# A change to a kernel

A Trainium2 kernel in raw Bass. Each change is traced through the code before it is run; then its result is given, and at the end why.

## The inputs

From the reference program:

~~~python
kernel_name = 'mk_lm_tower_d1_tok_ids256_r4_ca94a4'
~~~

The reference program's inputs, by name, type and shape:

~~~text
x: int32 [2, 1024]
L0_tok_embedding: float32 [32000, 64]
L0_tok_gates: float32 [32000]
L0_attn_ln_g: float32 [64]
L0_attn_ln_b: float32 [64]
L0_attn_w1: float32 [64, 64]
L0_attn_b1: float32 [64]
L0_attn_w2: float32 [64, 64]
L0_attn_b2: float32 [64]
L0_attn_w3: float32 [64, 64]
L0_attn_b3: float32 [64]
L0_attn_down_w: float32 [64, 128]
L0_attn_down_b: float32 [64]
L0_attn_hconv_w: float32 [64, 64, 3]
L0_attn_hconv_b: float32 [64]
L0_attn_f_inproj: float32 [2, 256, 64]
L0_attn_f_convw: float32 [2, 128, 4]
L0_attn_f_convb: float32 [2, 128]
L0_attn_f_xproj: float32 [2, 36, 128]
L0_attn_f_dtw: float32 [2, 128, 4]
L0_attn_f_dtb: float32 [2, 128]
L0_attn_f_Alog: float32 [2, 128, 16]
L0_attn_f_D: float32 [2, 128]
L0_attn_f_outw: float32 [2, 64, 128]
L0_attn_f_rms: float32 [2, 64]
L0_attn_b_inproj: float32 [2, 256, 64]
L0_attn_b_convw: float32 [2, 128, 4]
L0_attn_b_convb: float32 [2, 128]
L0_attn_b_xproj: float32 [2, 36, 128]
L0_attn_b_dtw: float32 [2, 128, 4]
L0_attn_b_dtb: float32 [2, 128]
L0_attn_b_Alog: float32 [2, 128, 16]
L0_attn_b_D: float32 [2, 128]
L0_attn_b_outw: float32 [2, 64, 128]
L0_attn_b_rms: float32 [2, 64]
L0_ffn_gate_w: float32 [64, 64]
L0_ffn_lattice_weights: float32 [64, 64, 64]
L0_ffn_out_w: float32 [64, 64]
L0_ffn_out_b: float32 [64]
L0_ffn_ln_g: float32 [64]
L0_ffn_ln_b: float32 [64]
~~~

## The kernel

This version passes the check below. Parts that the changes do not touch are left out, as marked.

~~~python
from contextlib import ExitStack
import concourse.bass as bass
from concourse import mybir
F32 = mybir.dt.float32
F32R = mybir.dt.float32r
I32 = mybir.dt.int32
U32 = mybir.dt.uint32
ALU = mybir.AluOpType
ACT = mybir.ActivationFunctionType
AX_X = mybir.AxisListType.X
P = 128
V, D = 32000, 64
NB, T = 2, 1024
J = T // P
NC = NB * J
HALF = NC // 2 * D
DI, NS, TAPS, RANK = 128, 16, 4, 4
GR = P // NS
NG = DI // GR
H = 512
BLOCKS = 4
STEPS = 2 * NG
E, TOPK = 64, 6
ES, DS = 16, 8
NE, ND = E // ES, D // DS
NZ = NB * NE * ND
EPS = 1e-5
GATE_L = 1e9
BIG = 3.0e38
LOG_MOST = 80.0
WX, WZ, CW, XB, XC, X4, DTW = 0, 128, 256, 512, 640, 768, 896
RMS, CONVB, DTB, WPACK = 1024, 1025, 1026, 1027
RES = NG + 1
IDN, SUM, ONE, IOTA, CEPS, C1, CPACK = 0, 128, 256, 384, 448, 449, 450
SEL, SELE, SPACK = 0, 1024, 1536
W1, W2, W3, DOWN, GATEW, OUTW, HCONV = 0, 64, 128, 192, 256, 320, 384
LNG, LNB, B1, HB, MPACK = 576, 577, 578, 579, 580
R_B2, R_DOWNB, R_LNG, R_LNB, R_B3, R_OUTB, R_FG, R_FB = range(8)
DA_RING, U_RING, DTA_RING, HC_RING, H_RING = 2, 3, 8, 8, 8
AHEAD = 4
LEAD = {5: 1, 6: 2, 7: 2, 8: 1, 15: 1, 16: 2, 17: 2, 18: 1}
CUT = 9
CLOSE = 7
PER_BLOCK = 25
ARENA = 34000
ZRING = 6
END = 12
OPEN, OPEN_LAG = 18, 6
OPEN_AT, OPEN_LATE = {11: 12, 15: 13, 16: 14, 18: 15}, {5: 16, 6: 17}
K_BC_SLOT = 23
K_XI, K_Z, K_DT, K_DP, K_MS, K_BC = range(6)
def group_of(k):
    return (k % 4) * 4 + k // 4
def step_no(unit, s):
    return 2 * STEPS * unit[0] + STEPS * unit[1] + s
def unit_no(unit):
    return 2 * unit[0] + unit[1]
def prep_no(unit, kind, k=0):
    i, b = unit
    if kind == K_MS:
        if isinstance(i, int) and unit == (0, 0):
            return k + 1
        i, b = (i, 0) if b else (i - 1, 1)
    first = 0 if b else 1
    at = {K_XI: 2 * k, K_Z: 2 * k + 1, K_DT: 4, K_DP: 4 + first + k, K_MS: 6 + first + k,
          K_BC: 8 + first + k}[kind]
    if isinstance(i, int) and (i, b) == (BLOCKS - 1, 1) and kind == K_BC:
        at -= 2
    return 2 + PER_BLOCK * i + 13 * b + at + 1
def x_at(i, b):
    return (NB * (i % 2) + b) * T
def x_no(slot, b, half):
    return 4 * slot + 2 * b + half + 1
def factor_steps(cur, nxt, s):
    def until(x):
        return x + AHEAD + LEAD.get(x, 0)
    first = until(s - 1) + 1 if s > -AHEAD else 0
    return [(u, t % STEPS) for t in range(first, until(s) + 1) for u in ((cur if t < STEPS else nxt),) if u is not None]
def run_slots(loop, slot, prepare, normalise, opening, close):
    for k in range(OPEN):
        opening(0, k)
        if k >= OPEN_LAG:
            opening(1, k - OPEN_LAG)
    for s in range(CUT, STEPS):
        normalise((0, 0), s)
        if s in OPEN_AT:
            opening(1, OPEN_AT[s])
    for s in range(STEPS):
        prepare((0, 0), s)
        if s in OPEN_LATE:
            opening(1, OPEN_LATE[s])
        if s == K_BC_SLOT - 1:
            for m in range(CUT, STEPS):
                normalise((0, 1), m)
    for s in range(-AHEAD, CUT):
        slot((0, 0), None, (0, 1), s)
        if s >= 0:
            prepare((0, 1), s)
    def rest_of_block(i, last):
        for s in range(CUT, STEPS):
            slot((i, 0), None, (i, 1), s)
            prepare((i, 1), s)
            if not last:
                normalise((i + 1, 0), s)
        for s in range(STEPS):
            slot((i, 1), (i, 0), None if last else (i + 1, 0), s)
            if not last:
                prepare((i + 1, 0), s)
                if s >= CUT:
                    normalise((i + 1, 1), s)
            elif s >= CLOSE:
                close(0, s - CLOSE)
        for s in range(CUT):
            slot(None if last else (i + 1, 0), (i, 1), None if last else (i + 1, 1), s)
            if not last:
                prepare((i + 1, 1), s)
            else:
                close(0, s + STEPS - CLOSE)
    with loop(0, BLOCKS - 1) as i:
        rest_of_block(i, False)
    rest_of_block(BLOCKS - 1, True)
def tower_kernel(nc, ids, table, wpack, outw, res, consts, spack, mpack, rows, lattice, out):
    with ExitStack() as ctx:
        def sb(name, shape, dt=F32):
            return ctx.enter_context(nc.sbuf_tensor(name, shape, dt))
        def sem(name):
            return ctx.enter_context(nc.semaphore(name))
# ... lines 128 to 130 left out
        bank = [ctx.enter_context(nc.psum_tensor(f"bank{i}", [P, H], F32)) for i in range(8)]
        da_bank, u_bank, y_bank, p_bank = bank[0:2], bank[2:5], bank[5:7], bank[7]
        cst = sb("cst", [P, CPACK])
        mix = sb("mix", [P, MPACK])
# ... lines 135 to 157 left out
        def cut(n):
            place[0] += n
            assert place[0] <= 45600
            return arena[:, place[0] - n:place[0]]
        xs = cut(2 * NB * T)
        after_xs = place[0]
        xn2 = cut(T + 4)
        scr_a, scr_b, scr_c, scr_r = cut(T), cut(T), cut(T), cut(T)
        dl, uu = cut(T), cut(T)
        xi, sz, brep, crep = [cut(T)], [cut(T)], [cut(T)], [cut(T)]
# ... lines 168 to 178 left out
        feat_t, x1p = cut(NB * T), cut(NB * (T + 2))
# ... lines 180 to 193 left out
        def tiles(ap, w=D):
            return ap.rearrange("p (c d) -> p c d", d=w)
        def stat(n):
            return small[:, n * NC:(n + 1) * NC]
        def tok_of(b):
            return tiles(tok, D + 1)[:, b * J:(b + 1) * J, :]
        def row_of(n, tiles_=NC):
            return row[:, n * D:(n + 1) * D].unsqueeze(1).to_broadcast([P, tiles_, D])
        def stat_of(b, n):
            return small[:, n * NC + b * J:n * NC + (b + 1) * J]
        def of_tile(ap):
            return ap.unsqueeze(2).to_broadcast([P, J, D])
        def halves(ap):
            return [ap[:, 0:HALF], ap[:, HALF:2 * HALF]]
# ... lines 208 to 212 left out
        idx_step, hard_step = sem("idx_step"), sem("hard_step")
        gathered = [sem(f"gathered{b}") for b in range(NB)]
        tanh_done, h_done = sem("tanh_done"), sem("h_done")
        ln_step, ln_square, ln_rstd, ln_log = ([sem(f"{n}{b}") for b in range(NB)]
                                               for n in ("ln_step", "ln_square", "ln_rstd", "ln_log"))
        xl_turned, xl_kept, x1_made, x1_kept = sem("xl_turned"), sem("xl_kept"), sem("x1_made"), sem("x1_kept")
        x1_zero, x2_made, x2_kept, conv_made = sem("x1_zero"), sem("x2_made"), sem("x2_kept"), sem("conv_made")
        a_capped, a_exp, a_neg, a_copied, a_fetched, xn_zero = sem("a_capped"), sem("a_exp"), sem("a_neg"), sem("a_copied"), sem("a_fetched"), sem("xn_zero")
        x_ready, x_squared, r_ready = sem("x_ready"), sem("x_squared"), sem("r_ready")
        xn_ready, w_scaled, xi_ready, z_ready = sem("xn_ready"), sem("w_scaled"), sem("xi_ready"), sem("z_ready")
        prep_mm, prep_read = sem("prep_mm"), sem("prep_read")
        dt_abs, dt_exp, dt_log, dt_made, u_made, hi_made, lo_made = (sem(n) for n in (
            "dt_abs", "dt_exp", "dt_log", "dt_made", "u_made", "hi_made", "lo_made"))
# ... lines 226 to 238 left out
        NZB = NZ // NB
        CLOSING = {0: (0, 1), 2: (2, 3), 3: (4, 5), 4: (6, 7), 8: (8, 9), 9: (10, 11), 10: (12,), 11: (13,),
                   13: (14, 15, 17), 15: (18, 19), 19: (20, 21), 20: (22,), 23: (23, 24), 25: (25,), 26: (26, 27),
                   28: (28, 29, 30), 29: (31,), 31: (32,)}
        ENDING = {1: (0, 1), 2: (3,), 4: (4, 5, 6), 6: (7, 8), 10: (9,), 11: (10, 11)}
# ... lines 244 to 263 left out
        SPREAD_AT = {0: [(0, 0), (0, NE), (0, NE + 1), (0, NE + 2)], 5: [], 6: [(0, 1)], 14: [(0, 2)], 21: [(0, 3)],
# ... lines 265 to 269 left out
        SPREADS = [part for m in sorted(SPREAD_AT) for part in SPREAD_AT[m]]
        REP_BANKS = 5
        def factors(m):
            b, n = divmod(m, NZB)
            ei, di = divmod(n, ND)
            after = max(SPREADS.index((b, NE + di)), SPREADS.index((b, ei))) + 1
            return xrep[di], srep[ei], 2 * after
        def products_until(eng, m):
            if sum(k < m for k in dve_z):
                eng.wait_ge(z_dve, sum(k < m for k in dve_z))
            if sum(k < m for k in pool_z):
                eng.wait_ge(z_pool, sum(k < m for k in pool_z))
        def second_bank(b, k):
            return bank[5] if b or k > 16 else bank[6]
        block = ctx.enter_context(nc.Block())
        @block.sync
        def _(sp):
            sp.dma_start(idx_i[:, :], ids.rearrange("b (p j) -> p b j", j=J)).then_inc(ids_in, 16)
            sp.dma_start(cst[:, :], consts).then_inc(cst_in, 16)
            sp.dma_start(mix[:, :], mpack).then_inc(mix_in, 16)
            sp.dma_start(row[:, :], rows).then_inc(row_in, 16)
            sp.dma_start(reside[:, :], res).then_inc(res_in, 16)
            sp.dma_start(sel_raw, spack).then_inc(sel_in, 16)
            sp.dma_start(wraw[:, :], wpack[0:P, :]).then_inc(w_in, 16)
            sp.dma_start(out_w[:, :], outw[0:P, :]).then_inc(outw_in, 16)
            def shift(unit):
                sp.wait_ge(xn_ready, unit_no(unit) + 1)
                sp.dma_start(xn2[D:2 * D, 2:2 + T], xn2[0:D, 3:3 + T]).then_inc(shifted, 16)
            def stack_up(unit, which):
                for k, (part, made, moved) in enumerate(((hi, hi_made, hi_moved), (lo, lo_made, lo_moved))):
                    sp.wait_ge(made, 2 * unit_no(unit) + which + 1)
                    for side in range(2):
                        cols = slice((2 * which + side) * T, (2 * which + side + 1) * T)
                        sp.dma_start(stack[unit[1]][k * D:(k + 1) * D, cols].bitcast(F32),
                                     part[side * D:(side + 1) * D, :].bitcast(F32)).then_inc(moved, 16)
            def moves(unit, after):
                stack_up(unit, 0)
                stack_up(unit, 1)
                if after is not None:
                    shift(after)
            shift((0, 0))
            moves((0, 0), (0, 1))
            with sp.Fori(0, BLOCKS - 1) as i:
                moves((i, 1), (i + 1, 0))
                sp.wait_ge(prep_read, prep_no((i, 1), K_BC, 3))
                sp.dma_start(wraw[:, :], wpack[bass.ds(i * P + P, P), :]).then_inc(w_in, 16)
                moves((i + 1, 0), (i + 1, 1))
                sp.wait_ge(out_mm, 4 * i + 4)
                sp.dma_start(out_w[:, :], outw[bass.ds(i * P + P, P), :]).then_inc(outw_in, 16)
            moves((BLOCKS - 1, 1), None)
            sp.wait_ge(lo_moved, 64 * 2 * BLOCKS)
            sp.wait_ge(hi_moved, 64 * 2 * BLOCKS)
            sp.wait_ge(prep_read, prep_no((BLOCKS - 1, 1), K_BC, 3))
            sp.wait_ge(yz_done, 4 * BLOCKS - 2)
            sp.dma_start(lat, lattice).then_inc(lat_in, 16)
            for b in range(NB):
                sp.wait_ge(out_ready, b + 1)
                sp.dma_start(out[b].rearrange("(p j) d -> p (j d)", j=J), c_mean[b]).then_inc(stored, 16)
            sp.wait_ge(stored, 32)
        @block.gpsimd
        def _(pool):
            pool.wait_ge(idx_step, 5)
            for c in range(NC):
                nc.gpsimd.indirect_dma_start(
                    tok[:, c * (D + 1):(c + 1) * (D + 1)], None, table[:, :],
                    bass.IndirectOffsetOnAxis(ap=idx_u[:, c:c + 1], axis=0)).then_inc(gathered[c // J], 16)
            def slot(cur, prev, nxt, s):
                unit, t = (cur, s - 1) if s >= 1 else (prev, STEPS - 1)
                if s < 0 or unit is None:
                    return
                b, half = unit[1], t // NG
                n = step_no(unit, t)
                pool.wait_ge(scan_done, n + 1)
                if not (isinstance(n, int) and n < HC_RING):
                    pool.wait_ge(hc_summed, n + 1 - HC_RING)
                nc.gpsimd.tensor_tensor(hcr[t % HC_RING], hst[t % H_RING], crep[b][:, half * H:(half + 1) * H],
                                        ALU.mult).then_inc(hc_done, 1)
            def normalise(unit, s):
                i, b = unit
                w = unit_no(unit)
                if s == 23:
                    pool.wait_ge(r_ready, w + 1)
                    if not isinstance(i, int) or w > 0:
                        last = (i, 0) if b else (i - 1, 1)
                        pool.wait_ge(prep_read, prep_no(last, K_Z, 1))
                    nc.gpsimd.tensor_tensor(xn2[0:D, 3:3 + T], xs[0:D, bass.ds(x_at(i, b), T)],
                                            scr_r[0:D, :], ALU.mult).then_inc(xn_ready, 1)
            def prepare(unit, s):
                b, w = unit[1], unit_no(unit)
                if s == 18:
                    pool.wait_ge(dt_log, w + 1)
                    nc.gpsimd.tensor_tensor(dl, dl, scr_c, ALU.add).then_inc(dt_made, 1)
                if s == 20:
                    pool.wait_ge(dt_made, w + 1)
                    nc.gpsimd.tensor_tensor(uu, dl, xi[b], ALU.mult).then_inc(u_made, 1)
            run_slots(pool.Fori, slot, prepare, normalise, lambda b, k: None, lambda b, k: None)
            for m in pool_z:
                x, scores, after = factors(m)
                pool.wait_ge(rep_kept, after)
                if m >= ZRING:
                    pool.wait_ge(z_used, m + 1 - ZRING)
                nc.gpsimd.tensor_tensor(zring[m % ZRING], x, scores, ALU.mult).then_inc(z_pool, 1)
        @block.scalar
        def _(act):
            eps, one = cst[:, CEPS:CEPS + 1], cst[:, C1:C1 + 1]
            def deviation(n, b):
                act.wait_ge(ln_step[b], 5 * n + 4)
                nc.scalar.activation(stat_of(b, 1), stat_of(b, 0), ACT.Ln, bias=eps, scale=1.0 / D) \
                    .then_inc(ln_log[b], 1)
                act.wait_ge(ln_log[b], n + 1)
                nc.scalar.activation(stat_of(b, 2), stat_of(b, 1), ACT.Exp, scale=-0.5).then_inc(ln_rstd[b], 1)
            def square(n, b, src, sq):
                act.wait_ge(ln_step[b], 5 * n + 3)
                nc.scalar.activation(sq, src, ACT.Square).then_inc(ln_square[b], 1)
# ... lines 384 to 390 left out
            nc.scalar.copy(a_cur[:, :], neg_a[:, 0:NG]).then_inc(a_copied, 1)
            def opening(b, k):
                if k == 0:
                    act.wait_ge(gathered[b], 16 * J)
                    nc.scalar.activation(stat_of(b, 3), tok_of(b)[:, :, D], ACT.Tanh).then_inc(tanh_done, 1)
                if k in (3, 8):
                    square((k - 3) // 5, b, o_a[b], o_b[b])
                if k in (5, 10):
                    deviation((k - 5) // 5, b)
                if k == 13:
                    for half in range(2):
                        q = 2 * b + half
                        act.wait_ge(xl_turned, q + 1)
                        nc.scalar.activation(feat_t[0:D, q * H:(q + 1) * H], bank[half][0:D, :], ACT.Identity,
                                             bias=mix[0:D, LNB:LNB + 1], scale=mix[0:D, LNG:LNG + 1]) \
                            .then_inc(xl_kept, 1)
                if k == 15:
                    x1_v = x1p[0:D, b * (T + 2) + 1:b * (T + 2) + 1 + T].rearrange("p (t j) -> p j t", j=J)
                    for half in range(2):
                        act.wait_ge(x1_made, 2 * b + half + 1)
                        nc.scalar.activation(x1_v[:, 4 * half:4 * half + 4, :],
                                             bank[2 + half][0:D, :].rearrange("p (j t) -> p j t", j=4),
                                             ACT.Identity, bias=mix[0:D, B1:B1 + 1]).then_inc(x1_kept, 1)
            def normalise(unit, s):
                i, b = unit
                w = unit_no(unit)
                if s == 10:
                    act.wait_ge(x_ready, x_no(i, b, 1))
                    if not isinstance(i, int) or w > 0:
                        act.wait_ge(xn_ready, w)
                    nc.scalar.activation(scr_r[0:D, :], xs[0:D, bass.ds(x_at(i, b), T)], ACT.Square) \
                        .then_inc(x_squared, 1)
                if s == 17:
                    for half, src in enumerate((p_bank, y_bank[1])):
                        act.wait_ge(prep_mm, prep_no(unit, K_MS, half))
                        nc.scalar.activation(scr_r[0:D, half * H:(half + 1) * H], src[0:D, :], ACT.Ln,
                                             bias=eps[0:D, :]).then_inc(prep_read, 1)
                    act.wait_ge(prep_read, prep_no(unit, K_MS, 1))
                    nc.scalar.activation(scr_r[0:D, :], scr_r[0:D, :], ACT.Exp, scale=-0.5).then_inc(r_ready, 1)
            def prepare(unit, s):
                i, b = unit
                w = unit_no(unit)
                later = not (isinstance(i, int) and w < 2)
                if s == 2:
                    act.wait_ge(prep_mm, prep_no(unit, K_XI, 0))
                    nc.scalar.activation(xi[b][:, 0:H], p_bank[:, :], ACT.Identity,
                                         bias=wraw[:, CONVB:CONVB + 1]).then_inc(prep_read, 1)
                if s == 3:
                    act.wait_ge(prep_mm, prep_no(unit, K_Z, 0))
                    nc.scalar.copy(sz[b][:, 0:H], y_bank[0][:, :]).then_inc(prep_read, 1)
                if s == 5:
                    if later:
                        act.wait_ge(yz_done, 2 * w - 2)
                    act.wait_ge(prep_mm, prep_no(unit, K_XI, 1))
                    nc.scalar.activation(xi[b][:, H:2 * H], p_bank[:, :], ACT.Identity,
                                         bias=wraw[:, CONVB:CONVB + 1]).then_inc(prep_read, 1)
                    act.wait_ge(prep_mm, prep_no(unit, K_Z, 1))
                    nc.scalar.copy(sz[b][:, H:2 * H], y_bank[0][:, :]).then_inc(prep_read, 1)
                if s == 7:
                    if b == 0:
                        act.wait_ge(prep_mm, prep_no(unit, K_DT))
                        nc.scalar.copy(w_dt[:, :], p_bank[:, 0:DI]).then_inc(prep_read, 1)
                    act.wait_ge(prep_read, prep_no(unit, K_Z, 1))
                    nc.scalar.activation(xi[b], xi[b], ACT.Silu).then_inc(xi_ready, 1)
                    nc.scalar.activation(sz[b], sz[b], ACT.Silu).then_inc(z_ready, 1)
                if s == 8 and b == 0 and not isinstance(i, int):
                    nc.scalar.copy(a_next[:, :], neg_a[:, bass.ds(i * NG, NG)]).then_inc(a_fetched, 1)
                if s in (12, 13):
                    half = s - 12
                    src = (p_bank, y_bank[1])[half]
                    act.wait_ge(prep_mm, prep_no(unit, K_DP, half))
                    nc.scalar.activation(scr_a[:, half * H:(half + 1) * H], src[:, :], ACT.Abs,
                                         bias=wraw[:, DTB:DTB + 1]).then_inc(dt_abs, 1)
                    nc.scalar.activation(dl[:, half * H:(half + 1) * H], src[:, :], ACT.Relu,
                                         bias=wraw[:, DTB:DTB + 1]).then_inc(prep_read, 1)
                if s == 14:
                    act.wait_ge(dt_abs, 2 * w + 2)
                    nc.scalar.activation(scr_b[:, :], scr_a[:, :], ACT.Exp, scale=-1.0).then_inc(dt_exp, 1)
                if s == 17:
                    act.wait_ge(dt_exp, w + 1)
                    nc.scalar.activation(scr_c[:, :], scr_b[:, :], ACT.Ln, bias=one).then_inc(dt_log, 1)
                if s in (21, 25):
                    k = (s - 21) // 4
                    act.wait_ge(u_made if k else dt_made, w + 1)
                    if k or not (isinstance(i, int) and w == 0):
                        act.wait_ge(hi_moved, 64 * w + 32 * k)
                        act.wait_ge(lo_made, 2 * w + k)
                    nc.scalar.copy(hi[:, :], uu if k else dl).then_inc(hi_made, 1)
                if s in (24, 26):
                    half = (s - 24) // 2
                    for k, (dst, src) in enumerate(((brep[b], p_bank), (crep[b], y_bank[0]))):
                        act.wait_ge(prep_mm, prep_no(unit, K_BC, 2 * half + k))
                        nc.scalar.copy(dst[:, half * H:(half + 1) * H], src[:, :]).then_inc(prep_read, 1)
# ... lines 484 to 498 left out
            def slot(cur, prev, nxt, s):
                for unit, t in factor_steps(cur, nxt, s):
                    factor(unit, t)
# ... lines 502 to 532 left out
            def end(b, k):
                if k == 1:
                    act.wait_ge(z_used, NZB * (b + 1))
                    nc.scalar.copy(c_feat[b][:, 0:H], bank[6 + b][:, :]).then_inc(lat_kept, 1)
                if k == 6:
                    square(4, b, c_a[b], c_b[b])
                if k == 8:
                    deviation(4, b)
# ... lines 541 to 559 left out
        def _(dve):
            def centre(n, b, src, cen):
                nc.vector.tensor_reduce(stat_of(b, 4), tiles(src), AX_X, ALU.add).then_inc(ln_step[b], 1)
                dve.wait_ge(ln_step[b], 5 * n + 1)
                nc.vector.tensor_scalar(stat_of(b, 5), stat_of(b, 4), -1.0 / D, None, ALU.mult).then_inc(ln_step[b], 1)
                dve.wait_ge(ln_step[b], 5 * n + 2)
                nc.vector.tensor_tensor(tiles(cen), tiles(src), of_tile(stat_of(b, 5)), ALU.add).then_inc(ln_step[b], 1)
            def sum_squares(n, b, sq):
                dve.wait_ge(ln_square[b], n + 1)
                nc.vector.tensor_reduce(stat_of(b, 0), tiles(sq), AX_X, ALU.add).then_inc(ln_step[b], 1)
            def scale(n, b, cen, dst):
                dve.wait_ge(ln_rstd[b], n + 1)
                nc.vector.tensor_tensor(tiles(dst), tiles(cen), of_tile(stat_of(b, 2)), ALU.mult).then_inc(ln_step[b], 1)
# ... lines 573 to 581 left out
            nc.vector.tensor_copy(idx_u[:, :], idx_g[:, :]).then_inc(idx_step, 1)
            nc.vector.memset(xn2[:, :], 0.0).then_inc(xn_zero, 1)
            nc.vector.memset(x1p[:, :], 0.0).then_inc(x1_zero, 1)
            dve.wait_ge(res_in, 16)
            nc.vector.tensor_scalar(alog[:, :].rearrange("p (i g) -> p i g", g=NG),
                                    reside[:, :].rearrange("p (i g) -> p i g", g=RES)[:, :, 0:NG],
                                    LOG_MOST, None, ALU.min).then_inc(a_capped, 1)
            dve.wait_ge(a_exp, 1)
            nc.vector.tensor_scalar(neg_a[:, :], alog[:, :], -1.0, None, ALU.mult).then_inc(a_neg, 1)
            def opening(b, k):
                mine = slice(b * J * D, (b + 1) * J * D)
                g, whole, k0 = tok_of(b)[:, :, D], whole_i[:, b * J:(b + 1) * J], 9 * b
                if k == 0:
# ... lines 595 to 608 left out
                    nc.vector.scalar_tensor_tensor(stat_of(b, 7), stat_of(b, 6), 0.0, stat_of(b, 6), ALU.is_lt,
                                                   ALU.add).then_inc(hard_step, 1)
                    dve.wait_ge(hard_step, k0 + 6)
                    dve.wait_ge(tanh_done, b + 1)
                    nc.vector.scalar_tensor_tensor(stat_of(b, 8), stat_of(b, 7), 1.0 / GATE_L, stat_of(b, 3),
                                                   ALU.mult, ALU.mult).then_inc(hard_step, 1)
                    dve.wait_ge(cst_in, 16)
                    nc.vector.tensor_tensor(tiles(o_a[b]), cst[:, IOTA:IOTA + D].unsqueeze(1).to_broadcast([P, J, D]),
# ... lines 617 to 631 left out
                if k == 7:
                    dve.wait_ge(ln_step[b], 5)
                    centre(1, b, hn[:, mine], o_a[b])
                if k == 11:
                    scale(1, b, o_a[b], o_b[b])
                if k == 15:
                    dve.wait_ge(row_in, 16)
                    dve.wait_ge(x2_made, b + 1)
                    nc.vector.tensor_tensor(tiles(x2[:, mine]), tiles(bank[4][:, :]), row_of(R_B2, J), ALU.add) \
                        .then_inc(x2_kept, 1)
                if k == 17:
                    for half in range(2):
                        q = 2 * b + half
                        dve.wait_ge(conv_made, q + 1)
                        nc.vector.tensor_scalar(xs[0:D, q * H:(q + 1) * H], bank[half][0:D, :],
                                                mix[0:D, HB:HB + 1], None, ALU.add).then_inc(x_ready, 1)
                    dve.wait_ge(x_ready, 2 * b + 2)
                    back = nc.vector.tensor_copy(xs[0:D, (NB + b) * T:(NB + b + 1) * T],
# ... lines 650 to 652 left out
            def prepare(unit, s):
                i, b = unit
                w = unit_no(unit)
                if s == 0 and b == 0:
                    dve.wait_ge(w_in, 16 * i + 16)
                    nc.vector.scalar_tensor_tensor(
                        w_xi[:, :].rearrange("p (a d) -> p a d", a=2),
                        wraw[:, WX:WX + DI].unsqueeze(1).to_broadcast([P, 2, DI]), wraw[:, RMS:RMS + 1],
                        wraw[:, CW:CW + 2 * DI].rearrange("p (a d) -> p a d", a=2), ALU.mult, ALU.mult)
                    nc.vector.tensor_scalar(w_z[:, :], wraw[0:D, WZ:WZ + DI], wraw[0:D, RMS:RMS + 1], None,
                                            ALU.mult).then_inc(w_scaled, 1)
                if s in (22, 26):
                    k = (s - 22) // 4
                    dve.wait_ge(hi_made, 2 * w + k + 1)
                    if k or not (isinstance(i, int) and w == 0):
                        dve.wait_ge(lo_moved, 64 * w + 32 * k)
                    nc.vector.tensor_tensor(lo[:, :], uu if k else dl, hi[:, :].bitcast(F32), ALU.subtract) \
                        .then_inc(lo_made, 1)
            def finish(unit, half):
                i, b = unit
                cols = slice(half * H, (half + 1) * H)
                n = 2 * unit_no(unit) + half
                dve.wait_ge(hc_summed, step_no(unit, NG * (half + 1)))
                if half == 0:
                    dve.wait_ge(z_ready, unit_no(unit) + 1)
                nc.vector.scalar_tensor_tensor(yz[half], xi[b][:, cols],
                                               reside[:, bass.ds(i * RES + NG, 1)], y_bank[half][:, :],
                                               ALU.mult, ALU.add).then_inc(yd_done, 1)
                dve.wait_ge(yd_done, n + 1)
                nc.vector.tensor_tensor(yz[half], yz[half], sz[b][:, cols], ALU.mult).then_inc(yz_done, 1)
            def add_out(unit, half):
                i, b = unit
                dve.wait_ge(out_mm, 2 * unit_no(unit) + half + 1)
                nc.vector.tensor_tensor(xs[0:D, bass.ds(x_at(i, b) + half * H, H)],
                                        xs[0:D, bass.ds(x_at(i, b) + half * H, H)], y_bank[half][0:D, :],
                                        ALU.add).then_inc(x_ready, 1)
            def scan(unit, t):
                half, k = divmod(t, NG)
# ... lines 691 to 693 left out
                if half == 1:
                    initial = last_h[:, k:k + 1]
                    dve.wait_ge(last_saved, 4 * unit_no(unit) + k // 4 + 1)
                else:
                    initial = 0.0
                dve.wait_ge(bx_done, n + 1)
                dve.wait_ge(dta_ready, n + 1)
                nc.vector.tensor_tensor_scan(hst[t % H_RING], dta[t % DTA_RING], u_bank[t % U_RING][:, :], initial,
                                             ALU.mult, ALU.add).then_inc(scan_done, 1)
            def slot(cur, prev, nxt, s):
                if s < 0:
                    return
                if cur is not None:
                    n = step_no(cur, s)
                    half = s // NG
                    dve.wait_ge(u_mm, n + 1)
                    nc.vector.tensor_tensor(u_bank[s % U_RING][:, :], u_bank[s % U_RING][:, :],
                                            brep[cur[1]][:, half * H:(half + 1) * H], ALU.mult).then_inc(bx_done, 1)
                if s >= 1 and cur is not None:
                    scan(cur, s - 1)
                if 5 <= s <= NG + 1 and s % 4 == 1 and cur is not None:
                    k = s - 5
                    dve.wait_ge(scan_done, step_no(cur, k + 4))
                    nc.vector.tensor_copy(
                        last_h[:, k:k + 4],
                        hst_all.rearrange("p (k t) -> p k t", t=H)[:, k % H_RING:k % H_RING + 4, H - 1]) \
                        .then_inc(last_saved, 1)
                if s == 0 and prev is not None:
                    scan(prev, STEPS - 1)
                if s == 20 and cur is not None:
                    finish(cur, 0)
                if s == 22 and cur is not None:
                    add_out(cur, 0)
                if s == 4 and prev is not None:
                    finish(prev, 1)
                if s == 6 and prev is not None:
                    add_out(prev, 1)
            def close(b, k):
# ... lines 732 to 805 left out
                if k == 28:
                    dve.wait_ge(gate_step, g0 + 5)
                    dve.wait_ge(gate_exp, b + 1)
                    nc.vector.tensor_tensor(c_weighed[b], c_b[b], c_mean[b], ALU.mult).then_inc(gate_step, 1)
                    dve.wait_ge(gate_step, g0 + 6)
                    nc.vector.tensor_reduce(stat_of(b, 9), tiles(c_weighed[b]), AX_X, ALU.add).then_inc(gate_step, 1)
                if k == 29:
                    dve.wait_ge(gate_step, g0 + 7)
                    nc.vector.reciprocal(stat_of(b, 10), stat_of(b, 9)).then_inc(gate_step, 1)
                    dve.wait_ge(gate_step, g0 + 8)
                    nc.vector.tensor_tensor(tiles(c_gate[b]), tiles(c_weighed[b]), of_tile(stat_of(b, 10)),
                                            ALU.mult).then_inc(gate_step, 1)
                if k == 32:
                    for half, src in enumerate((p_bank, second_bank(b, k))):
# ... lines 820 to 824 left out
            def end(b, k):
# ... lines 826 to 848 left out
                    dve.wait_ge(end_step, e0 + 4)
                    nc.vector.tensor_tensor(tiles(c_a[b]), tiles(c_rest[b]), row_of(R_FB, J), ALU.add) \
                        .then_inc(end_step, 1)
                if k == 11:
                    dve.wait_ge(end_step, e0 + 5)
                    nc.vector.tensor_tensor(c_mean[b], c_a[b], h[:, mine], ALU.add).then_inc(out_ready, 1)
            run_slots(dve.Fori, slot, prepare, lambda unit, s: None, opening, close)
            for products, closing, ends in FFN_STEPS:
                for m in products:
                    if m in dve_z:
                        x, scores, after = factors(m)
                        dve.wait_ge(rep_kept, after)
                        if m >= ZRING:
                            dve.wait_ge(z_used, m + 1 - ZRING)
                        nc.vector.tensor_tensor(zring[m % ZRING], x, scores, ALU.mult).then_inc(z_dve, 1)
                for k in closing:
                    close(1, k)
# ... lines 866 to 868 left out
        def _(pe):
# ... lines 870 to 873 left out
            def turn_batch(src, banks, made):
                for half, dst in enumerate(banks):
                    for m in range(4):
                        c = 4 * half + m
                        last = nc.tensor.transpose(dst[0:D, m * P:(m + 1) * P], src[:, c * D:(c + 1) * D], ident)
                    last.then_inc(made, 1)
            def opening(b, k):
                if k == 12:
                    pe.wait_ge(ln_step[b], 10)
                    if b:
                        pe.wait_ge(x_ready, 2)
                    turn_batch(o_b[b], bank[0:2], xl_turned)
                if k == 14:
                    if b:
                        pe.wait_ge(x1_kept, 2)
                    for half in range(2):
                        q = 2 * b + half
                        pe.wait_ge(xl_kept, q + 1)
                        nc.tensor.matmul(bank[2 + half][0:D, :], mix[0:D, W1:W1 + D], feat_t[0:D, q * H:(q + 1) * H],
                                         start=True, stop=True).then_inc(x1_made, 1)
                    if b:
                        pe.wait_ge(x2_kept, 1)
                    for m in range(J):
                        c = J * b + m
                        last = nc.tensor.matmul(bank[4][:, m * D:(m + 1) * D], feat_t[0:D, c * P:(c + 1) * P],
                                                mix[0:D, W2:W2 + D], start=True, stop=True)
                    last.then_inc(x2_made, 1)
                if k == 16:
                    pe.wait_ge(x1_kept, 2 * b + 2)
                    pe.wait_ge(x1_zero, 1)
                    for half in range(2):
                        for m in range(3):
                            first = b * (T + 2) + half * H + m
                            last = nc.tensor.matmul(bank[half][0:D, :], mix[0:D, HCONV + m * D:HCONV + (m + 1) * D],
                                                    x1p[0:D, first:first + H], start=(m == 0), stop=(m == 2))
                        last.then_inc(conv_made, 1)
            def product(n, dst, lhs, rhs, more=None, back=2):
                if not (isinstance(n, int) and n <= back):
                    pe.wait_ge(prep_read, n - back)
                if more is None:
                    nc.tensor.matmul(dst, lhs, rhs, start=True, stop=True).then_inc(prep_mm, 1)
                else:
                    nc.tensor.matmul(dst, lhs, rhs, start=True, stop=False)
                    nc.tensor.matmul(dst, more[0], more[1], start=False, stop=True).then_inc(prep_mm, 1)
            def normalise(unit, s):
                w = unit_no(unit)
                if s in (14, 15):
                    half = s - 14
                    pe.wait_ge(x_squared, w + 1)
                    product(prep_no(unit, K_MS, half), (p_bank, y_bank[1])[half][:, :], cst[0:D, ONE:ONE + P],
                            scr_r[0:D, half * H:(half + 1) * H])
            def prepare(unit, s):
                i, b = unit
                w = unit_no(unit)
                if s == 1:
                    if b == 0:
                        pe.wait_ge(w_scaled, i + 1)
                    pe.wait_ge(xn_ready, w + 1)
                    pe.wait_ge(shifted, 16 * w + 16)
                if s in (1, 3):
                    half = (s - 1) // 2
                    o = half * H
                    product(prep_no(unit, K_XI, half), p_bank[:, :], w_xi[:, 0:DI], xn2[:, o:o + H],
                            (w_xi[:, DI:2 * DI], xn2[:, o + 2:o + 2 + H]))
                if s in (2, 4):
                    half = (s - 2) // 2
                    o = half * H + 3
                    product(prep_no(unit, K_Z, half), y_bank[0][:, :], w_z[:, :], xn2[0:D, o:o + H])
                if s == 6 and b == 0:
                    product(prep_no(unit, K_DT), p_bank[:, 0:DI], wraw[0:RANK, X4:X4 + DI],
                            wraw[0:RANK, DTW:DTW + DI])
                if s in (10, 11):
                    half = s - 10
                    o = half * H
                    if half == 0:
                        pe.wait_ge(xi_ready, w + 1)
                    elif not (isinstance(i, int) and w == 0):
                        pe.wait_ge(x_ready, x_no(i + 1, b, 1))
                    product(prep_no(unit, K_DP, half), (p_bank, y_bank[1])[half][:, :], w_dt[:, :],
                            xi[b][:, o:o + H], back=1 if b == 0 and half == 0 else 2)
                if s in (23, 25):
                    half = (s - 23) // 2
                    o = half * H
                    product(prep_no(unit, K_BC, 2 * half), p_bank[:, :], wraw[:, XB:XB + P], xi[b][:, o:o + H])
                    if half == 0 and not (isinstance(i, int) and w == 0):
                        last = (i, 0) if b else (i - 1, 1)
                        pe.wait_ge(x_ready, x_no(last[0] + 2, last[1], 0))
                    product(prep_no(unit, K_BC, 2 * half + 1), y_bank[0][:, :], wraw[:, XC:XC + P],
                            xi[b][:, o:o + H])
            def spread_step(unit, which, t, dst):
                half, k = divmod(t, NG)
                side, g = divmod(group_of(k), NG // 2)
                first = (2 * which + side) * T + half * H
                return nc.tensor.matmul(dst[:, :], sel[:, SEL + g * P:SEL + (g + 1) * P],
                                        stack[unit[1]][:, first:first + H], start=True, stop=True)
            def sum_states(unit, t0):
# ... lines 970 to 972 left out
                if k0 == 0:
# ... lines 974 to 976 left out
                    if isinstance(unit[0], int) and unit == (BLOCKS - 1, 1):
                        pe.wait_ge(prep_read, prep_no(unit, K_BC, 3))
                        if half == 1:
                            pe.wait_ge(q_kept, 2)
                    else:
                        nxt = (unit[0] + 1, 0) if unit[1] else (unit[0], 1)
                        kind = K_Z if half == 0 else K_DP if isinstance(nxt[0], int) and nxt == (BLOCKS - 1, 1) else K_MS
                        after = nxt if kind != K_MS else (nxt[0] + 1, 0) if nxt[1] else (nxt[0], 1)
                        pe.wait_ge(prep_read, prep_no(after, kind, 1))
                for k in range(k0, k0 + 4):
                    q, m = divmod(group_of(k), 4)
# ... lines 988 to 991 left out
            def out_product(unit, half):
                pe.wait_ge(yz_done, 2 * unit_no(unit) + half + 1)
                if unit[1] == 0 and half == 0:
                    pe.wait_ge(outw_in, 16 * unit[0] + 16)
                nc.tensor.matmul(y_bank[half][0:D, :], out_w[:, :], yz[half], start=True, stop=True) \
                    .then_inc(out_mm, 1)
            def slot(cur, prev, nxt, s):
                if s == -AHEAD:
                    pe.wait_ge(x_ready, 8)
                    pe.wait_ge(x1_kept, 4)
                    pe.wait_ge(x2_kept, 2)
                unit, t = (cur, s + 1) if s + 1 < STEPS else (nxt, 0)
                if unit is not None and s + 1 >= 0:
                    n = step_no(unit, t)
                    if t == 0:
                        pe.wait_ge(hi_moved, 64 * unit_no(unit) + 64)
                        pe.wait_ge(lo_moved, 64 * unit_no(unit) + 64)
                    back = U_RING if t >= U_RING else t + STEPS - (STEPS - 1 - (STEPS - 1 - t) % U_RING)
                    if not (isinstance(n, int) and n < U_RING):
                        pe.wait_ge(scan_done, n + 1 - back)
                    spread_step(unit, 1, t, u_bank[t % U_RING]).then_inc(u_mm, 1)
                for unit, t in factor_steps(cur, nxt, s):
                    n = step_no(unit, t)
                    if t == 0:
                        pe.wait_ge(hi_moved, 64 * unit_no(unit) + 32)
                        pe.wait_ge(lo_moved, 64 * unit_no(unit) + 32)
                    if not (isinstance(n, int) and n < DA_RING):
                        pe.wait_ge(dta_ready, n + 1 - DA_RING)
                    spread_step(unit, 0, t, da_bank[t % DA_RING]).then_inc(da_mm, 1)
                if s >= 6 and s % 4 == 2 and cur is not None:
                    sum_states(cur, s - 6)
                if s == 2 and prev is not None:
                    sum_states(prev, STEPS - 4)
                if s == 21 and cur is not None:
                    out_product(cur, 0)
                if s == 5 and prev is not None:
                    out_product(prev, 1)
            def close(b, k):
                if k == 1:
                    pe.wait_ge(cat_act, b + 1)
                    pe.wait_ge(cat_dve, b + 1)
                    if b == 0:
                        pe.wait_ge(prep_read, prep_no((BLOCKS - 1, 1), K_BC, 3))
                    else:
                        pe.wait_ge(gate_low, 2)
# ... lines 1037 to 1066 left out
            def end(b, k):
                if k == 3:
                    pe.wait_ge(lat_kept, b + 1)
                    if b:
                        pe.wait_ge(end_step, 3)
                    for half, dst in enumerate((bank[6 + b], bank[5])):
                        r_ = slice(half * D, (half + 1) * D)
                        for m in range(4):
                            last = nc.tensor.matmul(dst[:, m * D:(m + 1) * D], c_feat[b][r_, m * P:(m + 1) * P],
                                                    mix[r_, OUTW:OUTW + D], start=True, stop=True)
                        last.then_inc(proj_made, 1)
            run_slots(pe.Fori, slot, prepare, normalise, opening, close)
            def use_product(m):
                b, n = divmod(m, NZB)
                if m in pool_z:
                    pe.wait_ge(z_pool, pool_z.index(m) + 1)
                else:
                    pe.wait_ge(z_dve, dve_z.index(m) + 1)
                for half in range(2):
                    last = nc.tensor.matmul(bank[6 + b][half * D:(half + 1) * D, :], lat[:, n * D:(n + 1) * D],
                                            zring[m % ZRING][:, half * H:(half + 1) * H],
                                            start=(n == 0), stop=(n == NZB - 1), tile_position=(0, half * D))
                last.then_inc(z_used, 1)
# ... lines 1090 to 1135 left out
def kernel(**inputs):
# ... lines 1137 to 1158 left out
    mp = np.zeros((P, MPACK), np.float32)
    t = "L0_attn_"
    mp[:D, W1:W1 + D], mp[:D, W2:W2 + D], mp[:D, W3:W3 + D] = a[t + "w1"].T, a[t + "w2"].T, a[t + "w3"].T
    mp[:, DOWN:DOWN + D] = a[t + "down_w"].T
    mp[:D, GATEW:GATEW + E] = a["L0_ffn_gate_w"].T
    mp[:D, OUTW:OUTW + D] = mp[D:, OUTW:OUTW + D] = a["L0_ffn_out_w"].T
    for k in range(3):
        mp[:D, HCONV + k * D:HCONV + (k + 1) * D] = a[t + "hconv_w"][:, :, k].T
    mp[:D, LNG], mp[:D, LNB], mp[:D, B1], mp[:D, HB] = a[t + "ln_g"], a[t + "ln_b"], a[t + "b1"], a[t + "hconv_b"]
    rows = np.concatenate([a[t + "b2"], a[t + "down_b"], a[t + "ln_g"], a[t + "ln_b"], a[t + "b3"],
                           a["L0_ffn_out_b"], a["L0_ffn_ln_g"], a["L0_ffn_ln_b"]])
    arrays = {
        "ids": np.ascontiguousarray(a["x"]),
        "table": np.concatenate([a["L0_tok_embedding"], a["L0_tok_gates"][:, None]], axis=1),
# ... lines 1173 to 1183 left out
    aps = [nc.dram_tensor("in_" + k, v.shape, mybir.dt.from_np(v.dtype), kind="ExternalInput").ap()
           for k, v in arrays.items()]
    out = nc.dram_tensor("out_0", (NB, T, D), F32, kind="ExternalOutput").ap()
# ... lines 1187 to 1190 left out
~~~

## The check

Each version is built for the chip and then run in the instruction-level simulator with its race detector on. The run must end, and the outputs must be finite and agree with the reference within bounds. A version can fail by a data race, a semaphore race, a deadlock, NaN or inf, wrong values, a read of memory that it has not written, or a refusal by the build. The simulator fills memory that was never written with NaN and refuses most reads of bytes that still belong to an earlier tile.

## Change 1, to the kernel above

~~~diff
--- before.py
+++ after.py
@@ -34,7 +34,7 @@
 IDN, SUM, ONE, IOTA, CEPS, C1, CPACK = 0, 128, 256, 384, 448, 449, 450
 SEL, SELE, SPACK = 0, 1024, 1536
 W1, W2, W3, DOWN, GATEW, OUTW, HCONV = 0, 64, 128, 192, 256, 320, 384
-LNG, LNB, B1, HB, MPACK = 576, 577, 578, 579, 580
+LNG, LNB, B1, HB, MPACK = 512, 513, 514, 515, 516
 R_B2, R_DOWNB, R_LNG, R_LNB, R_B3, R_OUTB, R_FG, R_FB = range(8)
 DA_RING, U_RING, DTA_RING, HC_RING, H_RING = 2, 3, 8, 8, 8
 AHEAD = 4
@@ -46,8 +46,7 @@
 ZRING = 6
 END = 12
 OPEN, OPEN_LAG = 18, 6
-OPEN_AT, OPEN_LATE = {11: 12, 15: 13, 16: 14, 18: 15}, {5: 16, 6: 17}
-K_BC_SLOT = 23
+OPEN_AT, OPEN_LATE = {11: 12, 15: 13, 16: 14, 18: 15}, {7: 16, 8: 17}
 K_XI, K_Z, K_DT, K_DP, K_MS, K_BC = range(6)
 def group_of(k):
     return (k % 4) * 4 + k // 4
@@ -89,9 +88,8 @@
         prepare((0, 0), s)
         if s in OPEN_LATE:
             opening(1, OPEN_LATE[s])
-        if s == K_BC_SLOT - 1:
-            for m in range(CUT, STEPS):
-                normalise((0, 1), m)
+        if s >= CUT:
+            normalise((0, 1), s)
     for s in range(-AHEAD, CUT):
         slot((0, 0), None, (0, 1), s)
         if s >= 0:
@@ -216,7 +214,7 @@
         ln_step, ln_square, ln_rstd, ln_log = ([sem(f"{n}{b}") for b in range(NB)]
                                                for n in ("ln_step", "ln_square", "ln_rstd", "ln_log"))
         xl_turned, xl_kept, x1_made, x1_kept = sem("xl_turned"), sem("xl_kept"), sem("x1_made"), sem("x1_kept")
-        x1_zero, x2_made, x2_kept, conv_made = sem("x1_zero"), sem("x2_made"), sem("x2_kept"), sem("conv_made")
+        x1_again, x1_zero, x2_made, x2_kept, conv_made = sem("x1_again"), sem("x1_zero"), sem("x2_made"), sem("x2_kept"), sem("conv_made")
         a_capped, a_exp, a_neg, a_copied, a_fetched, xn_zero = sem("a_capped"), sem("a_exp"), sem("a_neg"), sem("a_copied"), sem("a_fetched"), sem("xn_zero")
         x_ready, x_squared, r_ready = sem("x_ready"), sem("x_squared"), sem("r_ready")
         xn_ready, w_scaled, xi_ready, z_ready = sem("xn_ready"), sem("w_scaled"), sem("xi_ready"), sem("z_ready")
@@ -281,6 +279,24 @@
                 eng.wait_ge(z_pool, sum(k < m for k in pool_z))
         def second_bank(b, k):
             return bank[5] if b or k > 16 else bank[6]
+        def pool_share_of_norm(eng, ops, unit, s):
+            i, b = unit
+            w = unit_no(unit)
+            if s == 23:
+                eng.wait_ge(r_ready, w + 1)
+                if not isinstance(i, int) or w > 0:
+                    last = (i, 0) if b else (i - 1, 1)
+                    eng.wait_ge(prep_read, prep_no(last, K_Z, 1))
+                ops.tensor_tensor(xn2[0:D, 3:3 + T], xs[0:D, bass.ds(x_at(i, b), T)],
+                                  scr_r[0:D, :], ALU.mult).then_inc(xn_ready, 1)
+        def pool_share(eng, ops, unit, s):
+            b, w = unit[1], unit_no(unit)
+            if s == 18:
+                eng.wait_ge(dt_log, w + 1)
+                ops.tensor_tensor(dl, dl, scr_c, ALU.add).then_inc(dt_made, 1)
+            if s == 20:
+                eng.wait_ge(dt_made, w + 1)
+                ops.tensor_tensor(uu, dl, xi[b], ALU.mult).then_inc(u_made, 1)
         block = ctx.enter_context(nc.Block())
         @block.sync
         def _(sp):
@@ -345,23 +361,11 @@
                 nc.gpsimd.tensor_tensor(hcr[t % HC_RING], hst[t % H_RING], crep[b][:, half * H:(half + 1) * H],
                                         ALU.mult).then_inc(hc_done, 1)
             def normalise(unit, s):
-                i, b = unit
-                w = unit_no(unit)
-                if s == 23:
-                    pool.wait_ge(r_ready, w + 1)
-                    if not isinstance(i, int) or w > 0:
-                        last = (i, 0) if b else (i - 1, 1)
-                        pool.wait_ge(prep_read, prep_no(last, K_Z, 1))
-                    nc.gpsimd.tensor_tensor(xn2[0:D, 3:3 + T], xs[0:D, bass.ds(x_at(i, b), T)],
-                                            scr_r[0:D, :], ALU.mult).then_inc(xn_ready, 1)
+                if not (isinstance(unit[0], int) and unit == (0, 0)):
+                    pool_share_of_norm(pool, nc.gpsimd, unit, s)
             def prepare(unit, s):
-                b, w = unit[1], unit_no(unit)
-                if s == 18:
-                    pool.wait_ge(dt_log, w + 1)
-                    nc.gpsimd.tensor_tensor(dl, dl, scr_c, ALU.add).then_inc(dt_made, 1)
-                if s == 20:
-                    pool.wait_ge(dt_made, w + 1)
-                    nc.gpsimd.tensor_tensor(uu, dl, xi[b], ALU.mult).then_inc(u_made, 1)
+                if not (isinstance(unit[0], int) and unit == (0, 0)):
+                    pool_share(pool, nc.gpsimd, unit, s)
             run_slots(pool.Fori, slot, prepare, normalise, lambda b, k: None, lambda b, k: None)
             for m in pool_z:
                 x, scores, after = factors(m)
@@ -635,6 +639,12 @@
                 if k == 11:
                     scale(1, b, o_a[b], o_b[b])
                 if k == 15:
+                    x1_v = x1p[D:2 * D, b * (T + 2):b * (T + 2) + T].rearrange("p (t j) -> p j t", j=J)
+                    for half in range(2):
+                        dve.wait_ge(x1_made, 2 * b + half + 1)
+                        nc.vector.tensor_scalar(x1_v[:, 4 * half:4 * half + 4, :],
+                                                bank[2 + half][0:D, :].rearrange("p (j t) -> p j t", j=4),
+                                                mix[0:D, B1:B1 + 1], None, ALU.add).then_inc(x1_again, 1)
                     dve.wait_ge(row_in, 16)
                     dve.wait_ge(x2_made, b + 1)
                     nc.vector.tensor_tensor(tiles(x2[:, mine]), tiles(bank[4][:, :]), row_of(R_B2, J), ALU.add) \
@@ -661,6 +671,8 @@
                         wraw[:, CW:CW + 2 * DI].rearrange("p (a d) -> p a d", a=2), ALU.mult, ALU.mult)
                     nc.vector.tensor_scalar(w_z[:, :], wraw[0:D, WZ:WZ + DI], wraw[0:D, RMS:RMS + 1], None,
                                             ALU.mult).then_inc(w_scaled, 1)
+                if isinstance(i, int) and w == 0:
+                    pool_share(dve, nc.vector, unit, s)
                 if s in (22, 26):
                     k = (s - 22) // 4
                     dve.wait_ge(hi_made, 2 * w + k + 1)
@@ -668,6 +680,9 @@
                         dve.wait_ge(lo_moved, 64 * w + 32 * k)
                     nc.vector.tensor_tensor(lo[:, :], uu if k else dl, hi[:, :].bitcast(F32), ALU.subtract) \
                         .then_inc(lo_made, 1)
+            def normalise(unit, s):
+                if isinstance(unit[0], int) and unit == (0, 0):
+                    pool_share_of_norm(dve, nc.vector, unit, s)
             def finish(unit, half):
                 i, b = unit
                 cols = slice(half * H, (half + 1) * H)
@@ -852,7 +867,7 @@
                 if k == 11:
                     dve.wait_ge(end_step, e0 + 5)
                     nc.vector.tensor_tensor(c_mean[b], c_a[b], h[:, mine], ALU.add).then_inc(out_ready, 1)
-            run_slots(dve.Fori, slot, prepare, lambda unit, s: None, opening, close)
+            run_slots(dve.Fori, slot, prepare, normalise, opening, close)
             for products, closing, ends in FFN_STEPS:
                 for m in products:
                     if m in dve_z:
@@ -886,6 +901,7 @@
                 if k == 14:
                     if b:
                         pe.wait_ge(x1_kept, 2)
+                        pe.wait_ge(x1_again, 2)
                     for half in range(2):
                         q = 2 * b + half
                         pe.wait_ge(xl_kept, q + 1)
@@ -900,13 +916,15 @@
                     last.then_inc(x2_made, 1)
                 if k == 16:
                     pe.wait_ge(x1_kept, 2 * b + 2)
+                    pe.wait_ge(x1_again, 2 * b + 2)
                     pe.wait_ge(x1_zero, 1)
                     for half in range(2):
-                        for m in range(3):
-                            first = b * (T + 2) + half * H + m
-                            last = nc.tensor.matmul(bank[half][0:D, :], mix[0:D, HCONV + m * D:HCONV + (m + 1) * D],
-                                                    x1p[0:D, first:first + H], start=(m == 0), stop=(m == 2))
-                        last.then_inc(conv_made, 1)
+                        first = b * (T + 2) + half * H
+                        nc.tensor.matmul(bank[half][0:D, :], mix[:, HCONV:HCONV + D], x1p[:, first:first + H],
+                                         start=True, stop=False)
+                        nc.tensor.matmul(bank[half][0:D, :], mix[0:D, HCONV + D:HCONV + 2 * D],
+                                         x1p[0:D, first + 2:first + 2 + H], start=False, stop=True) \
+                            .then_inc(conv_made, 1)
             def product(n, dst, lhs, rhs, more=None, back=2):
                 if not (isinstance(n, int) and n <= back):
                     pe.wait_ge(prep_read, n - back)
@@ -999,6 +1017,7 @@
                 if s == -AHEAD:
                     pe.wait_ge(x_ready, 8)
                     pe.wait_ge(x1_kept, 4)
+                    pe.wait_ge(x1_again, 4)
                     pe.wait_ge(x2_kept, 2)
                 unit, t = (cur, s + 1) if s + 1 < STEPS else (nxt, 0)
                 if unit is not None and s + 1 >= 0:
@@ -1162,8 +1181,8 @@
     mp[:, DOWN:DOWN + D] = a[t + "down_w"].T
     mp[:D, GATEW:GATEW + E] = a["L0_ffn_gate_w"].T
     mp[:D, OUTW:OUTW + D] = mp[D:, OUTW:OUTW + D] = a["L0_ffn_out_w"].T
-    for k in range(3):
-        mp[:D, HCONV + k * D:HCONV + (k + 1) * D] = a[t + "hconv_w"][:, :, k].T
+    for k, (rows_, at) in enumerate(((slice(0, D), HCONV), (slice(D, 2 * D), HCONV), (slice(0, D), HCONV + D))):
+        mp[rows_, at:at + D] = a[t + "hconv_w"][:, :, k].T
     mp[:D, LNG], mp[:D, LNB], mp[:D, B1], mp[:D, HB] = a[t + "ln_g"], a[t + "ln_b"], a[t + "b1"], a[t + "hconv_b"]
     rows = np.concatenate([a[t + "b2"], a[t + "down_b"], a[t + "ln_g"], a[t + "ln_b"], a[t + "b3"],
                            a["L0_ffn_out_b"], a["L0_ffn_ln_g"], a["L0_ffn_ln_b"]])
~~~

### Trace

1. Hunks in the diff's order.
 - LNG..MPACK move from 576..580 to 512..516 (`mix` columns).
 - `OPEN_LATE` becomes `{7: 16, 8: 17}` and `K_BC_SLOT` goes.
 - `run_slots`: `normalise((0, 1), s)` follows `prepare((0, 0), s)` for s >= CUT, instead of one batch at s = 22.
 - New semaphore `x1_again`.
 - Two shared helpers take Pool's bodies for `xn2`, `dl` and `uu`. Pool skips unit (0,0) and the Vector engine runs it.
 - Vector `opening` k = 15 also writes x1 to `x1p[D:2*D]` from banks 2 and 3.
 - PE waits on `x1_again` at k = 14, k = 16 and s = -AHEAD. The conv becomes two matmuls, K = 128 then K = 64.
 - Host `mp` packs taps 0 and 1 over rows 0..127, and tap 2 at HCONV + D.

2. Does the packing overlap or lose columns? HCONV = 384: columns 384..447 hold tap 0 in rows 0..63 and tap 1 in rows 64..127, and columns 448..511 hold tap 2. LNG starts at 512 and the last scalar is column 515, so MPACK = 516 fits exactly. OUTW ends at 383. The whole of `mix` arrives by `sp.dma_start(mix[:, :], mpack)`, so the lower rows are written.

3. Does the stacked conv compute the same sum? With base = b*(T+2), the upper rows hold x1[j] at base + 1 + j. The new lower write starts at `b * (T + 2)`, so it holds x1[j] at base + j. For half 1 the first matmul reads base + 512..base + 1023. Upper rows give padded positions for tap 0. Lower rows at c equal upper rows at c + 1, which is tap 1. The second reads `first + 2`, up to base + 1025, for tap 2. Every lower column read is written: j = 0..1023. `start=True, stop=False`, then `start=False, stop=True`, accumulates over the same bank and partitions 0..63. Values agree.

4. Is the new Vector instruction legal and ordered? The PSUM input starts at partition 0, the scalar `mix[0:D, B1:B1 + 1]` at 0, and the fp32 output at 64. There is one tensor input, and an output quadrant different from the input's is only a hold in the Trainium skill's page "VectorE: DVE Perf Modes". The 3-D shapes are [64, 4, 128] on both sides. The memset of `x1p[:, :]` precedes it on the Vector engine, with many self-waits between (`ln_step`). For PE, `pe.wait_ge(x1_again, 2 * b + 2)` covers both halves before the conv. For b = 1, `pe.wait_ge(x1_again, 2)` covers the overwriting of banks 2 and 3. At s = -AHEAD the wait for 4 covers later `u_bank` writes.

5. Do two engines meet in one bank? The Scalar engine waits `x1_made` 2b+half+1 and reads `bank[2 + half][0:D, :]`. The Vector engine waits for the same value and reads the same bytes. For b = 0, half 0, both start at `x1_made` = 1, and no line orders them. Neither writes the bank, so no byte depends on the order. The page "PSUM — Partial Sum Buffer" nevertheless counts reads against reads of two engines on one bank × quadrant as a collision on silicon. The check is a simulator with a race detector; whether it reports two unordered reads is not shown. This stays open as the one real exposure.

6. Do PE product numbers still match issue order? For (0,0): XI and Z at s = 1..4 are 3, 4, 5, 6; DT is 7 at s = 6; DP is 8, 9 at s = 10, 11. K_MS for (0,1) maps to (0,0) with first = 1: 10, 11, now issued at s = 14, 15. BC is 12..15 at s = 23, 25. The order is unchanged. MS half 0 waits `prep_read` >= 8, after DP half 0's Relu; half 1 waits 9. The Scalar engine reads DP at s = 12, 13, MS at s = 17 and BC at s = 24, 26: the same sequence.

7. Can the interleaving deadlock? Scalar `normalise((0, 1), 10)` waits `x_ready` 4, raised by Vector `opening(1, 17)` at s = 8. That needs `conv_made` 4 from PE at s = 7, which needs `x1_kept` 4 and `x1_again` 4, both issued at slot 16 of the earlier loop. Before s = 8 the Vector engine has only the weight scaling at s = 0. At s = 18 it waits `dt_log` 1, raised by the Scalar engine at s = 17. At s = 20 it waits its own `dt_made`. At s = 22 it waits `hi_made` 1 from s = 21, whose wait is `dt_made` 1. Scalar s = 17 for MS needs PE's s = 14, 15, which need `x_squared` 2 from s = 10. No cycle.

8. In the first phase Vector `normalise((0, 0), 23)` waits `r_ready` 1. Its `opening(1, 15)` is at s = 16, earlier, so the `x1_again` counts that PE's k = 14 and k = 16 wait for are not held behind it. PE's `prepare` s = 1 then takes `xn_ready` 1 and the shift. This closes.

9. Can the split increments race? `xn_ready` goes 0 to 1 by Vector and 1 to 2 by Pool. Pool's (0,1) waits `prep_read` of (0,0) K_Z, which follows PE's wait for `xn_ready` 1. `dt_made` 2 follows `dt_log` 2, which the Scalar engine issues after its own wait for `dt_made` 1. `u_made` 2 follows the same engine's wait for `u_made` 1 at s = 25. Each first increment is therefore observed before the second can occur.

10. Are the moved data hazards covered? `scr_r` is read by Vector for (0,0), and Scalar's Square for (0,1) waits `xn_ready` 1. `xn2` is rewritten by Pool only after `prep_read` K_Z 1 = 6, after both XI products (3 and 5). `uu` and `dl` for unit (0,0) keep the same waits. Vector's `xs` and `scr_r` inputs both start at partition 0. The xn2 memset lies earlier on the Vector queue and is ordered through `x_ready`, `x_squared` and `r_ready`.

11. Does a buffer sharing the arena with `x1p` get written before the later conv? The placement lines are partly left out. The conv sits at PE s = 7, ahead of DP at s = 10, so Scalar writes following DP are ordered after it. The earlier `xi` and `sz` writes at s = 2..5 are the only ones that now pass it. `xi`, `sz` and `x1p` come from separate `cut` calls, but any reset between them is unseen, so nothing printed shows an overlap.

12. Weighing: values, counts, deadlock and semaphore order close. The riskiest new access is Vector's read of `bank[2 + half]` beside Scalar's read. Its bytes are made safe by `x1_made` before, and by `x1_kept` plus `x1_again` after, but the two reads are unordered. If the detector counts reads against reads in a bank, the failure is B. As a data race it needs a write, and none is present, so a pass is somewhat likelier.

Verdict before the run: it passes the check (chance of passing: 58 in 100).

### Result

The version failed with a data race.

~~~text
PsumBankConflict: PSUM bank conflict (core 0): Activation READ(bank2) and the earlier DVE READ(bank2) both use PSUM bank 2, partitions 0-31, and nothing orders them: the earlier instruction is DVE instruction #48 and engine Activation is only synchronized with DVE instructions through #47.
Prior Instruction I-2125 : DVE TensorScalarPtr wait:S[x1_made]>=1 out=[dt.float32@arena_set+2199556:[[34000, 64], [1, 4], [8, 128]]] in=[dt.float32@bank2_set:[[512, 64], [1, 512]], dt.float32@mix_set+514:[[516, 64], [1, 1]]] op0=AluOpType.add reverse0=False op1=AluOpType.bypass reverse1=False apply_transpose=False is_tensor_scalar_addr=False is_scalar_tensor_tensor=False is_tensor_tensor_scan=False negate_second_output=False  update:S[x1_again]++1
Current Instruction I-951 : ACT Activation wait:S[x1_made]>=1 out=[dt.float32@arena_set+23557:[[34000, 64], [1, 4], [8, 128]]] in=[dt.float32@bank2_set:[[512, 64], [1, 512]], dt.float32@mix_set+514:[[516, 64], [1, 1]], 1, 0] func=ActivationFunctionType.Identity  update:S[x1_kept]++1
~~~

## Trying a fix

Step 5 found it: the DVE TensorScalarPtr (#48) and the Activation, both held only by `x1_made` >= 1, read bank2 unordered. Each `half` of both batches needs one reader held behind the other; waiting for `x1_kept` in Vector's added loop leaves the original Scalar path alone.

~~~diff
--- before.py
+++ after.py
@@ -643,4 +643,5 @@
                     for half in range(2):
                         dve.wait_ge(x1_made, 2 * b + half + 1)
+                        dve.wait_ge(x1_kept, 2 * b + half + 1)
                         nc.vector.tensor_scalar(x1_v[:, 4 * half:4 * half + 4, :],
                                                 bank[2 + half][0:D, :].rearrange("p (j t) -> p j t", j=4),
~~~

Scalar raises `x1_kept` once per half, so counts 1 to 4 match Vector's waits, and each Vector read follows Scalar's read of the same bank. Scalar's k = 15 needs only `x1_made`, so no cycle forms; PE still waits for both readers before overwriting. No storage is added. The remaining risk is a second fault in the moved first-unit work or left-out lines, which the early stop hid. Chance of passing: 88 in 100.

The patched version passed the check.

The run confirms that the added `x1_kept` wait removes the conflict and that no second fault shows in the check; the patched version was not run on a chip. The patch cures the fault and gives up only the overlap of the two reads of one half. The `x1_made` wait above it is now redundant, though harmless. Making Scalar wait for `x1_again` would order the same pair the other way.

## Why change 1 failed

The rule comes from the result and from the Trainium skill's PSUM page: two engines may not be on one bank × quadrant at once, even when both only read. On a chip that page measured a Scalar read with a Vector read raising `PSUM_COLLISION`, with mostly wrong data for colliding readers. In the kernel before the change, Scalar was the only reader of this result.

The trace in hindsight. Step 5 found the exact pair, then stated "Neither writes the bank, so no byte depends on the order", and step 12 repeated it as "As a data race it needs a write". The PSUM page that step 5 cited says that colliding readers mostly get wrong data, and the result counts the bank conflict as a data race. Both identical `x1_made` waits were printed, so the missing order was plain and should have decided the forecast.

Smaller errors: steps 7 and 8 put `opening(1, 15)` at slot 16, step 7 for both engines. `OPEN_AT` gives `18: 15`, and slot 16 holds k = 14. The conclusions survive, since 18 is still before 23.

Step 4 misstates the hold: the page it cites compares an output's start quadrant with that of the last output into the same memory, not with the instruction's own input. Its conclusion stands, because a hang needs an instruction with two SBUF tensor inputs and this one has none.

Step 11 says the `xi` and `sz` writes at s = 2..5 newly pass the conv. They depend on products PE issued by s = 4, so the old conv at s = 5 did not order them either. What newly can pass is Scalar's s = 7 work, the `w_dt` copy and the two Silu activations.

To carry over. When a change gives a PSUM bank a second reader on another engine, of the same bytes or not, check that a semaphore orders the two readers on each bank × quadrant. Waiting on the same producer semaphore does not, and two reads count as a conflict.
